# A change to a kernel

A Trainium2 kernel in raw Bass. Each change is traced through the code before it is run; then its result is given, and at the end why.

## The inputs

From the reference program:

~~~python
kernel_name = 'mk_decoder_postln_d2_seqx_r8_702ef8'
~~~

The reference program's inputs, by name, type and shape:

~~~text
x: float32 [16, 100, 128]
ctx_1024: float32 [16, 1444, 128]
_lenS2: int32 [16]
L0_attn_decay: float32 [128]
L0_attn_Wr: float32 [128, 128]
L0_attn_br: float32 [128]
L0_attn_Wg: float32 [128, 128]
L0_attn_bg: float32 [128]
L0_attn_Wo: float32 [128, 128]
L0_attn_bo: float32 [128]
L0_attn_ln_w: float32 [128]
L0_attn_ln_b: float32 [128]
L0_xattn_Wq: float32 [128, 1024]
L0_xattn_Wk: float32 [128, 1024]
L0_xattn_Wv: float32 [128, 1024]
L0_xattn_Wo: float32 [1024, 128]
L0_xattn_q_norm_w: float32 [64]
L0_xattn_k_norm_w: float32 [64]
L0_ffn_router_weight: float32 [8, 128]
L0_ffn_router_bias: float32 [8]
L0_ffn_gate_up_proj: float32 [8, 128, 512]
L0_ffn_gate_up_bias: float32 [8, 512]
L0_ffn_down_proj: float32 [8, 256, 128]
L0_ffn_down_bias: float32 [8, 128]
L1_attn_Wq: float32 [128, 128]
L1_attn_bq: float32 [128]
L1_attn_Wk: float32 [128, 128]
L1_attn_bk: float32 [128]
L1_attn_Wv: float32 [128, 128]
L1_attn_bv: float32 [128]
L1_attn_Wo: float32 [128, 128]
L1_attn_bo: float32 [128]
L1_xattn_Wq: float32 [16, 128, 8]
L1_xattn_bq: float32 [16, 8]
L1_xattn_Wk: float32 [16, 128, 8]
L1_xattn_bk: float32 [16, 8]
L1_xattn_Wv: float32 [16, 128, 8]
L1_xattn_bv: float32 [16, 8]
L1_xattn_Wo: float32 [128, 128]
L1_xattn_bo: float32 [128]
L1_ffn_gate_w: float32 [128, 8]
L1_ffn_gate_b: float32 [8]
L1_ffn_W1: float32 [8, 128, 512]
L1_ffn_b1: float32 [8, 512]
L1_ffn_W2: float32 [8, 512, 128]
L1_ffn_b2: float32 [8, 128]
~~~

## The kernel

This version passes the check below. Parts that the changes do not touch are left out, as marked.

~~~python
from contextlib import ExitStack
import concourse.bass as bass
from concourse import mybir
ALU = mybir.AluOpType
ACT = mybir.ActivationFunctionType
F32 = mybir.dt.float32
BF16 = mybir.dt.bfloat16
F32R = mybir.dt.float32r
I32 = mybir.dt.int32
AX_X = mybir.AxisListType.X
B, L, D = 16, 100, 128
T = B * L
S = 1444
CH = 12
# ... lines 15 to 22 left out
STACK = 3 * 4 * HD1
# ... lines 24 to 28 left out
def off(c):
    return SP_FULL * c + min(c, S % CH)
# ... lines 31 to 320 left out
def cross_attention_0(nc, k, ctxT_d, ctxN_d, x, xT, wq, wkq, wvo, ctx_in, ctx_high, ctx_low, wk_high, wk_low, ahead):
    NS = 2 * CH
    with Net(nc) as n:
# ... lines 324 to 346 left out
        ring = n.ps("ring", 4)
# ... lines 348 to 373 left out
        s_exp = n.sem("s_exp")
# ... lines 375 to 379 left out
        ITEMS = NS + 2
        TAIL_STEP, DEN_STEP = 3, 15
        TAIL_ITEM, DEN_ITEM = TAIL_STEP, DEN_STEP + 1
        item_of = [s + (s >= TAIL_STEP) + (s >= DEN_STEP) for s in range(NS)]
# ... lines 384 to 387 left out
        norms_at = [[] for s in range(NS)]
        for i in range(NS):
            norms_at[FIRST_NORM + i * 3 // 4].append(i)
        def unit(b, i):
            if isinstance(b, int) and b >= B - 1 and i > 0 or isinstance(b, int) and b >= B:
                return UNITS * B + (1 if b == B - 1 else 2)  - 1
            return UNITS * (b + 1) + i - 1
        def twice(b, i):
            return 3 if isinstance(b, int) and b == -1 and i == 8 else 1
        before = [("q", 1), ("q", 2)] + [("k", s) for s in range(8)] + [("t", 3), ("t", 4)]
        for s in range(8, NS):
# ... lines 399 to 401 left out
        def norm_bank(j, s):
            return pvb if isinstance(j, int) and j == 0 and s % 2 else knb
        block = n.ctx.enter_context(nc.Block())
        @block.sync
        def _(sp):
# ... lines 407 to 420 left out
            with sp.Fori(0, (B - 2) // 2) as i:
                for u in range(2):
                    sp.wait_ge(s_ctx_low, 2 * i + u + 1)
                    load_turned(2 * i + u + 2)
                    sp.wait_ge(s_pv, NS * (2 * i + u + 1))
# ... lines 426 to 434 left out
        def _(pe):
            def key_norm_unit(j, u, s):
                c = s // 2
                if not (isinstance(j, int) and j == 0):
                    pe.wait_ge(s_sq, NS * j + s)
                elif s >= 2:
                    pe.wait_ge(s_sq, s - 1)
                at, heads = slice(off(c), off(c) + rows(c)), slice(512 * (s % 2), 512 * (s % 2) + 512)
# ... lines 443 to 446 left out
            def qbank(b, i):
                if not (isinstance(b, int) and b == -1 and i == 1):
# ... lines 449 to 476 left out
            def slot(b, i):
                if not (isinstance(b, int) and b == 0 and i < 2):
                    pe.wait_ge(s_free, ITEMS * b + i - 1)
                return 2 * (i % 2)
            def den_item(b, i, half, done):
                r = slot(b, i)
                pe.wait_ge(s_acc, done)
                for a in range(2):
                    t = pe.matmul(ring[:, r + a, 0:4 * L], k["ones"][0:SP_MAX, :],
                                  acc[half][:, a * 4 * L:(a + 1) * 4 * L], start=True, stop=True)
                t.then_inc(s_item, 1)
            def score(b, u, s):
# ... lines 489 to 492 left out
                for a in range(2):
                    at = slice(off(c), off(c) + rows(c))
                    heads = slice(half * HALF + a * 4 * L, half * HALF + (a + 1) * 4 * L)
                    dst = ring[0:rows(c), r + a, 0:4 * L]
# ... lines 497 to 499 left out
                t.then_inc(s_item, 2 if isinstance(b, int) and b == 0 and s == TAIL_STEP - 1 else 1)
            def weigh(b, u, s):
                c = s % CH
                if c == 0 and not (isinstance(b, int) and b == 0 and s == 0):
                    pe.wait_ge(s_oraw, 2 * b + s // CH)
                pe.wait_ge(s_exp, NS * b + s + 1)
# ... lines 506 to 510 left out
            def batch(b, u, nth, prep=True, tail=True):
                for s in range(NS):
                    if s == TAIL_STEP and tail:
                        den_item(b, TAIL_ITEM, 1, NS * b)
                    if s == DEN_STEP:
                        den_item(b, DEN_ITEM, 0, NS * b + CH)
# ... lines 517 to 524 left out
                    elif tail:
                        weigh(b - 1, 1 - u, NS - LAG + s)
# ... lines 527 to 545 left out
            for s in range(NS - LAG, NS):
                weigh(B - 1, 1, s)
            den_item(B, 0, 1, NS * B)
            out_unit(B, 0, 1, 2 * B)
        @block.scalar
        def _(act):
            def keep_high(j, u):
                act.wait_ge(s_ctx_in, 16 * j)
                if not (isinstance(j, int) and j < 2):
# ... lines 555 to 560 left out
            def square(j, s):
                r = rows(s // 2)
                act.wait_ge(s_kn, NS * j + s + 1)
                if not (isinstance(j, int) and j == 0 and s < 2):
                    act.wait_ge(s_ss, NS * j + s - 1)
# ... lines 566 to 570 left out
            def key_root(j):
                act.wait_ge(s_ss, NS * (j + 1))
                act.activation(ksd[:, :, :].rearrange("p c h -> p (c h)"), kss[:, :, :].rearrange("p c h -> p (c h)"),
                               ACT.Sqrt, bias=k["eps"][0:SP_MAX, 0:1], scale=1.0 / HD0).then_inc(s_ksd, 1)
            def batch(b, u, nth, prep=True, tail=True):
                for s in range(NS):
# ... lines 577 to 583 left out
                    act.activation(p[s % 4][0:r, :], p[s % 4][0:r, :], ACT.Exp,
                                   bias=bias[u][0:r, c:c + 1]).then_inc(s_exp, 1)
# ... lines 586 to 605 left out
        def _(pool):
# ... lines 607 to 610 left out
            def take_tokens(j):
                if not (isinstance(j, int) and j == 0):
# ... lines 613 to 617 left out
            def batch(b, u, nth, prep=True, tail=True):
                for s in range(NS):
# ... lines 620 to 629 left out
                    if c == 1:
                        if not (isinstance(b, int) and b == 0):
                            pool.wait_ge(s_item, ITEMS * b + TAIL_ITEM + 1 if half else ITEMS * (b - 1) + DEN_ITEM + 1)
                        pool.wait_ge(s_exp, NS * b + s + 1)
                        pool.tensor_tensor(acc[half][0:r, :], p[(s - 1) % 4][0:r, :], p[s % 4][0:r, :],
                                           ALU.add).then_inc(s_acc, 2)
                    else:
                        pool.wait_ge(s_exp, NS * b + s + 1)
                        pool.wait_ge(s_acc, NS * b + s)
# ... lines 639 to 644 left out
        def _(dve):
            def sum_squares(j, s):
                r = rows(s // 2)
                dve.wait_ge(s_sq, NS * j + s + 1)
# ... lines 649 to 682 left out
            def scale_scores(b, u, s):
# ... lines 684 to 688 left out
                if not (isinstance(b, int) and b == 0 and s < 4):
                    dve.wait_ge(s_pv, NS * b + s - 3)
                    dve.wait_ge(s_acc, NS * b + s - 3)
                scale = krs[u][0:r, c, 8 * half:8 * half + 8].rearrange("p (a h) -> p a h", a=2)
                dve.tensor_tensor(p[s % 4][0:r, :].rearrange("p (a h l) -> p a h l", a=2, h=4),
                                  ring[0:r, 2 * (i % 2):2 * (i % 2) + 2, 0:4 * L].rearrange("p a (h l) -> p a h l", h=4),
                                  scale.unsqueeze(3).to_broadcast([r, 2, 4, L]), ALU.mult)\
                   .then_inc(s_free, 2 if isinstance(b, int) and b == 0 and s == TAIL_STEP - 1 else 1)
            def take_bias(j, u):
                if not (isinstance(j, int) and j < 2):
                    dve.wait_ge(s_exp, NS * (j - 1))
                dve.tensor_scalar(bias[u][:, :], k["mask_bias"][:, bass.ds(j, 1), :].rearrange("p b c -> p (b c)"),
                                  0.0, None, ALU.add).then_inc(s_bias, 1)
            def take_sums(b, half):
                dve.wait_ge(s_pv, NS * b + CH * (half + 1))
                dve.tensor_copy(oraw[:, :].rearrange("p (a n) -> p a n", a=2), pvb[:, :, 0:4 * L]).then_inc(s_oraw, 1)
            def take_softmax_sums(b, i):
                dve.wait_ge(s_item, ITEMS * b + i + 1)
                r = 2 * (i % 2)
                dve.tensor_copy(rden[:, :].rearrange("p (a n) -> p a n", a=2), ring[:, r:r + 2, 0:4 * L])\
# ... lines 709 to 717 left out
            def batch(b, u, nth, prep=True, tail=True):
                for s in range(NS):
# ... lines 720 to 879 left out
def experts(nc, tag, k, x, x_high, x_low, w_high, w_low, b_up, w_down, b_downT, shareT, pick, gated):
# ... lines 881 to 883 left out
    with Net(nc) as n:
# ... lines 885 to 904 left out
        SLOTS = 4 // products
# ... lines 906 to 912 left out
        def first(g, e=0, m=1):
            return isinstance(g, int) and g == 0 and e < m
        @block.tensor
        def _(pe):
# ... lines 917 to 921 left out
            def ups(g, e):
                for j in range(chunks):
                    u = chunks * e + j
                    if not first(g, u, SLOTS):
                        if gated:
                            pe.wait_ge(s_gate, U * g + u + 1 - SLOTS)
                            pe.wait_ge(s_up, U * g + u + 1 - SLOTS)
                        else:
                            pe.wait_ge(s_hid, U * g + u + 1 - SLOTS)
                    for v in range(products):
                        dst = banks[:, products * (u % SLOTS) + v, 0:N]
# ... lines 933 to 1204 left out
def cross_attention_1(nc, k, ctxT_d, x, xT, ahead):
    NS = 2 * CH
    SLOTS = 3
    LAG = 2
    TILES = -(-HEADS * L // D)
    THIRDS = [(off(0), off(4)), (off(4), off(8)), (off(8), S)]
    with Net(nc) as n:
# ... lines 1212 to 1214 left out
        kstack = [n.sb(f"c1_kstack{u}", [D, 4, S], F32R) for u in range(2)]
# ... lines 1216 to 1218 left out
        qbias = n.sb("c1_qbias", [STACK, 4])
        qall = n.sb("c1_qall", [STACK, 4, L])
        qparts = n.sb("c1_qparts", [STACK, 4, L], F32R)
        qstack = [n.sb(f"c1_qstack{u}", [STACK + 1, TILES * D], F32R) for u in range(2)]
# ... lines 1223 to 1231 left out
        ring = n.ps("c1_ring", SLOTS)
        pvb = n.ps("c1_pvb", 1)
        denb = n.ps("c1_denb", 1)
        aux = n.ps("c1_aux", SLOTS)
# ... lines 1236 to 1248 left out
        s_score = n.sem("c1_s_score")
        s_exp = n.sem("c1_s_exp")
# ... lines 1251 to 1257 left out
        def unit(b, i):
            if isinstance(b, int) and b >= B - 1:
                return UNITS * B + b - (B - 1)
            return UNITS * (b + 1) + i
        def twice(b, i):
            return 2 if isinstance(b, int) and b <= 0 and i == TAIL - 1 else 1
# ... lines 1264 to 1274 left out
            batch(B - 1, 1, 0, prep=False)
        def planned(s, prep, tail):
            for i in plan.get(s, []):
                if tail if i == TAIL else prep:
                    yield i
        @block.sync
        def _(sp):
            def load(b, u):
                sp.dma_start(ctxT[u][:, :], ctxT_d[bass.ds(b, 1), :, :].rearrange("b d s -> (b d) s"))\
                  .then_inc(s_ctx[u], 16)
            def stack_keys(b, u):
                sp.wait_ge(s_ufree, unit(b - 1, 3))
                for g in range(4):
                    for part, src in enumerate((khigh, khigh, klow)):
                        sp.dma_start(kstack[u][32 * part:32 * part + 32, g, :].bitcast(F32),
                                     src[32 * g:32 * g + 32, :].bitcast(F32)).then_inc(s_stack, 16)
            def send_row(b, u):
                sp.wait_ge(s_ufree, unit(b - 1, TURN) + 1)
                sp.dma_start(qstack[u][STACK:STACK + 1, :].bitcast(F32).rearrange("a (t p) -> a t p", t=TILES),
                             neg[:, :].bitcast(F32)).then_inc(s_row, 16)
            load(0, 0)
            load(1, 1)
            stack_keys(0, 0)
            for dst, src in ahead:
                sp.dma_start(dst, src).then_inc(s_ahead, 16)
            send_row(0, 0)
            with sp.Fori(0, (B - 2) // 2) as i:
                for u in range(2):
                    b = 2 * i + u
                    sp.wait_ge(s_unit, unit(b - 1, TAIL))
                    load(b + 2, u)
                    stack_keys(b + 1, 1 - u)
                    send_row(b + 1, 1 - u)
            stack_keys(B - 1, 1)
            send_row(B - 1, 1)
            sp.wait_ge(s_ahead, 16 * len(ahead))
        @block.tensor
        def _(pe):
            def do(b, u, i):
                before = unit(b, i)
                last = isinstance(b, int) and b >= B - 1
                if last:
                    pe.wait_ge(s_ufree, before)
                elif not (isinstance(b, int) and b == -1 and i < SLOTS):
                    pe.wait_ge(s_ufree, before + 1 - SLOTS)
                bank = i % SLOTS
                if i < 3:
                    lo, hi = THIRDS[i]
                    t = pe.matmul(aux[:, bank, 0:hi - lo], k["wk2"][:, :], ctxT[u][:, lo:hi], start=True, stop=True)
                elif i == 3:
                    tokens = xT[:, bass.ds((b + 1) * L, L)]
                    for g in range(4):
                        pe.matmul(aux[0:STACK, bank, g * L:(g + 1) * L], k["wq2_thrice"][:, g, :], tokens,
                                  start=True, stop=True)
                    t = pe.matmul(aux[:, bank, 4 * L:5 * L], k["wq2"][:, :], tokens, start=True, stop=True)
                elif i < TAIL:
                    for a in range(4):
                        c = 4 * (i - 4) + a
                        t = pe.matmul(aux[0:rows(c), bank, a * D:(a + 1) * D], ctxT[u][:, off(c):off(c) + rows(c)],
                                      k["wv2"][:, :], start=True, stop=True)
                elif i == TAIL:
                    pe.wait_ge(s_cat, b)
                    t = pe.matmul(aux[0:L, bank, 0:D], cat[:, :], k["wo2T"][:, :], start=True, stop=True)
                elif i < TURN:
                    t_, part = (i - MAXIMA) // 3, (i - MAXIMA) % 3
                    lo, hi = THIRDS[part]
                    if i == MAXIMA:
                        pe.wait_ge(s_k16, b + 2)
                        pe.wait_ge(s_q16, b + 2)
                    m = min(D, HEADS * L - t_ * D)
                    t = pe.matmul(aux[0:m, bank, 0:hi - lo], q16[:, t_ * D:t_ * D + m], k16[:, lo:hi],
                                  start=True, stop=True)
                else:
                    pe.wait_ge(s_neg, b + 2)
                    t = pe.transpose(aux[0:TILES, bank, 0:D], negmx[:, :], k["ident"][:, :])
                t.then_inc(s_unit, twice(b, i))
            def score(b, u, s):
                half, c = s // CH, s % CH
                r = rows(c)
                if s == 0:
# ... lines 1355 to 1366 stand in the diff
                if c == 0 and not (isinstance(b, int) and b == 0):
                    pe.wait_ge(s_take, 2 * b + half - 1)
                pe.wait_ge(s_exp, 2 * (NS * b + s + 1))
                st, sp_ = c == 0, c == CH - 1
                for a in range(2):
                    g = 2 * half + a
                    pe.matmul(pvb[32 * g:32 * g + 32, 0, 0:4 * L], v[u][0:r, c, 32 * g:32 * g + 32],
                              p[s % 4][0:r, a * 4 * L:(a + 1) * 4 * L], start=st, stop=sp_)
                for a in range(2):
                    q = (2 * half + a + 2) % 4
                    t = pe.matmul(denb[32 * q:32 * q + 32, 0, 0:4 * L], k["ones"][0:r, 0:32],
                                  p[s % 4][0:r, a * 4 * L:(a + 1) * 4 * L], start=st, stop=sp_)
                t.then_inc(s_pv, 1)
            def batch(b, u, nth, prep=True, tail=True):
                if prep:
                    pe.wait_ge(s_ctx[1 - u], 16 * nth)
                for s in range(NS):
                    units = list(planned(s, prep, tail))
                    first = max(0, len(units) - 2)
                    for i in units[:first]:
                        do(b, 1 - u, i)
                    score(b, u, s)
                    for i in units[first:first + 1]:
                        do(b, 1 - u, i)
                    if s >= LAG:
                        weigh(b, u, s - LAG)
                    elif tail:
                        weigh(b - 1, 1 - u, NS - LAG + s)
                    for i in units[first + 1:]:
                        do(b, 1 - u, i)
            pe.wait_ge(s_ctx[0], 16)
            for i in first_plan:
                do(-1, 0, i)
            pe.wait_ge(s_ones, 2)
            batches(pe, batch)
            for s in range(NS - LAG, NS):
                weigh(B - 1, 1, s)
            do(B, 0, TAIL)
        @block.scalar
        def _(act):
            def keep_high(b, i):
                if i == 0 and not (isinstance(b, int) and b == -1):
                    act.wait_ge(s_stack, 12 * 16 * (b + 1))
                    act.wait_ge(s_k16, b + 1)
                lo, hi = THIRDS[i]
                act.wait_ge(s_unit, unit(b, i) + 1)
                act.activation(khigh[:, lo:hi], aux[:, i % SLOTS, 0:hi - lo], ACT.Identity,
                               bias=k["bk2"][:, 0:1]).then_inc(s_high, 1)
            def keep_high_queries(b):
                act.wait_ge(s_ufree, unit(b, 3) + 1)
                if not (isinstance(b, int) and b == -1):
                    act.wait_ge(s_qstack, b + 1)
                act.activation(qparts[:, :, :], qall[:, :, :], ACT.Copy).then_inc(s_qhigh, 1)
            def narrow(b):
                act.wait_ge(s_ufree, unit(b, 3))
                act.wait_ge(s_high, 3 * (b + 2))
                act.activation(k16[:, :], khigh[:, :].bitcast(F32), ACT.Copy).then_inc(s_k16, 1)
            def batch(b, u, nth, prep=True, tail=True):
                for s in range(NS):
# ... lines 1426 to 1433 stand in the diff
                        keep_high(b, s)
                    if prep and s == 2:
                        keep_high_queries(b)
                        narrow(b)
            for i in range(3):
                keep_high(-1, i)
            keep_high_queries(-1)
            narrow(-1)
            batches(act, batch)
        @block.gpsimd
        def _(pool):
            def stack_queries(b, u):
                pool.wait_ge(s_ufree, unit(b, 3) + 1)
                if not (isinstance(b, int) and b == -1):
                    pool.wait_ge(s_neg, b + 1)
                pool.tensor_tensor(q16[:, :].rearrange("p (h l) -> p h l", h=HEADS), over_heads(k["head_of"][:, :], L),
                                   qT[:, :].unsqueeze(1).to_broadcast([D, HEADS, L]), ALU.mult).then_inc(s_q16, 1)
                pool.wait_ge(s_qhigh, b + 2)
                pool.wait_ge(s_q16, b + 2)
                low = slice(32, 64)
                pool.tensor_tensor(qparts[low, :, :], qall[low, :, :], qparts[low, :, :].bitcast(F32),
                                   ALU.subtract).then_inc(s_qlow, 1)
                pool.wait_ge(s_qlow, b + 2)
                for g in range(4):
                    t = pool.tensor_tensor(
                        qstack[u][0:STACK, 4 * g * L:4 * (g + 1) * L].rearrange("p (h l) -> p h l", h=4),
                        over_heads(k["head_in_four"][0:STACK, :], L),
                        qparts[:, g, :].bitcast(F32).unsqueeze(1).to_broadcast([STACK, 4, L]), ALU.mult)
                t.then_inc(s_qstack, 1)
            def batch(b, u, nth, prep=True, tail=True):
                if prep:
                    stack_queries(b, 1 - u)
            def set_ones(u):
                pool.memset(kstack[u][STACK:STACK + 1, :, :].bitcast(F32), 1.0).then_inc(s_ones, 1)
            set_ones(0)
            pool.wait_ge(s_ones, 1)
            stack_queries(-1, 0)
            pool.wait_ge(s_qstack, 1)
            set_ones(1)
            batches(pool, batch)
        @block.vector
        def _(dve):
            def take(b, u, i):
                dve.wait_ge(s_unit, unit(b, i) + 1)
                bank = aux[:, i % SLOTS, :]
                j = b + 1
                if i < 3:
                    lo, hi = THIRDS[i]
                    dve.wait_ge(s_high, 3 * j + i + 1)
                    dve.scalar_tensor_tensor(out=klow[:, lo:hi], in0=bank[:, 0:hi - lo], scalar=k["bk2"][:, 0:1],
                                             in1=khigh[:, lo:hi].bitcast(F32), op0=ALU.add,
                                             op1=ALU.subtract).then_inc(s_ufree, 1)
                elif i == 3:
                    if not (isinstance(b, int) and b == -1):
                        dve.wait_ge(s_q16, j)
                        dve.wait_ge(s_qlow, j)
                    dve.tensor_scalar(qT[:, :], bank[:, 4 * L:5 * L], k["bq2"][:, 0:1], HD1 ** -0.5, ALU.add, ALU.mult)
                    dve.scalar_tensor_tensor(out=qall[:, :, :], in0=bank[0:STACK, 0:4 * L].rearrange("p (g l) -> p g l", g=4),
                                             scalar=HD1 ** -0.5, in1=over_heads(qbias[:, :], L), op0=ALU.mult,
                                             op1=ALU.add).then_inc(s_ufree, 1)
                elif i < TAIL:
                    c = 4 * (i - 4)
                    r = rows(c)
                    dve.tensor_copy(v[u][0:r, c:c + 4, :].rearrange("p c d -> p (c d)"), bank[0:r, :])\
                       .then_inc(s_ufree, twice(b, i))
                elif i == TAIL:
                    xb = x[:, bass.ds(b - 1, 1), :].rearrange("l b d -> l (b d)")
                    dve.tensor_tensor(xb, xb, bank[0:L, 0:D], ALU.add).then_inc(s_ufree, 1)
                elif i < TURN:
                    t_, part = (i - MAXIMA) // 3, (i - MAXIMA) % 3
                    lo, hi = THIRDS[part]
                    m = min(D, HEADS * L - t_ * D)
                    dve.tensor_reduce(mx[0:m, t_, part:part + 1], bank[0:m, 0:hi - lo], AX_X,
                                      ALU.max).then_inc(s_ufree, 1)
                    if i == TURN - 1:
                        dve.wait_ge(s_ufree, unit(b, i) + 1)
                        dve.tensor_reduce(negmx[:, :], mx[:, :, :], AX_X, ALU.max, negate=True).then_inc(s_neg, 1)
                else:
                    if not (isinstance(b, int) and b == -1):
                        dve.wait_ge(s_row, 16 * j)
                    dve.tensor_copy(neg[:, :], bank[0:TILES, 0:D]).then_inc(s_ufree, 1)
            def take_half(b, half):
                lo = 64 * half
                for dst, src, at in ((own, pvb, lo), (own_den, denb, 64 - lo)):
                    dve.wait_ge(s_pv, NS * b + CH * (half + 1))
# ... lines 1519 to 1533 left out
            def batch(b, u, nth, prep=True, tail=True):
                for s in range(NS):
# ... lines 1536 to 1557 left out
def decoder(nc, a, out):
    with Net(nc) as n:
# ... lines 1560 to 1592 left out
        k["wq2_thrice"] = load("wq2_thrice", [D, 4, STACK])
        k["bq2_thrice"] = load("bq2_thrice", [STACK, 4])
# ... lines 1595 to 1746 left out
~~~

## The check

Each version is built for the chip and then run in the instruction-level simulator with its race detector on. The run must end, and the outputs must be finite and agree with the reference within bounds. A version can fail by a data race, a semaphore race, a deadlock, NaN or inf, wrong values, a read of memory that it has not written, or a refusal by the build. The simulator fills memory that was never written with NaN and refuses most reads of bytes that still belong to an earlier tile.

## Change 1, to the kernel above

~~~diff
--- before.py
+++ after.py
@@ -1355,12 +1355,13 @@
                     pe.wait_ge(s_row, 16 * (b + 1))
                     pe.wait_ge(s_stack, 12 * 16 * (b + 1))
                     pe.wait_ge(s_qstack, b + 1)
+                if not (isinstance(b, int) and b == 0 and s < 2):
+                    pe.wait_ge(s_exp, 2 * (NS * b + s) - 1)
                 for a in range(2):
                     g, i = 2 * half + a, 2 * s + a
-                    if not (isinstance(b, int) and b == 0 and i < SLOTS):
-                        pe.wait_ge(s_exp, 2 * NS * b + i + 1 - SLOTS)
-                    pe.matmul(ring[0:r, i % SLOTS, 0:4 * L], kstack[u][0:STACK + 1, g, off(c):off(c) + r],
-                                  qstack[u][:, 4 * g * L:4 * (g + 1) * L], start=True, stop=True).then_inc(s_score, 1)
+                    t = pe.matmul(ring[0:r, i % SLOTS, 0:4 * L], kstack[u][0:STACK + 1, g, off(c):off(c) + r],
+                                  qstack[u][:, 4 * g * L:4 * (g + 1) * L], start=True, stop=True)
+                t.then_inc(s_score, 1)
             def weigh(b, u, s):
                 half, c = s // CH, s % CH
                 r = rows(c)
@@ -1426,8 +1427,8 @@
                     r = rows(s % CH)
                     if not (isinstance(b, int) and b == 0 and s < 4):
                         act.wait_ge(s_pv, NS * b + s - 3)
+                    act.wait_ge(s_score, NS * b + s + 1)
                     for a in range(2):
-                        act.wait_ge(s_score, 2 * (NS * b + s) + a + 1)
                         act.activation(p[s % 4][0:r, a * 4 * L:(a + 1) * 4 * L], ring[0:r, (2 * s + a) % SLOTS, 0:4 * L],
                                        ACT.Exp).then_inc(s_exp, 1)
                     if prep and s < 3:
~~~

### Trace

1. Hunks, in order.
 - Hunk 1, `score` on the tensor queue: the two per-matmul waits on `s_exp` become one wait, `2 * (NS * b + s) - 1`, in front of the pair, skipped for b = 0 and s < 2. The two increments of `s_score` become one, on the second matmul. It touches `ring` banks `i % SLOTS`, with i = 2s + a and SLOTS = 3.
 - Hunk 2, `batch` on the scalar queue: the two waits `2 * (NS * b + s) + a + 1` become one, `NS * b + s + 1`, before the pair. The two `Exp` activations and their `s_exp` increments stay.

2. Count of `s_score`. Step s of batch b is pair number 24b + s, and one increment each brings the semaphore to 24b + s + 1 after it. The scalar queue waits for exactly that: 1 at (0,0), 25 at (1,0), 360 at (14,23) + 1 pair less than the last batch, and 384 at (15,23). The increment rides on matmul a = 1. The Trainium skill's tensor engine page says that matmuls complete in program order, so a = 0 has landed too. No printed line outside these two places waits on `s_score`; some vector lines are left out. The count is consistent.

3. Count of `s_exp`. It still rises by 2 per pair, so `weigh`, with `2 * (NS * b + s + 1)`, keeps its meaning: both halves of `p[s % 4]` are written. Its value at step s is met by activations that step s itself feeds.

4. Could the merged wait stall for ever? At s = 2, b = 0 it asks for 3, meaning i = 0, 1, 2 have been read. The third activation belongs to step 1, a = 0, and needs `s_score` >= 2, posted by step 1 already. At b = 1, s = 0 it asks for 47, which is step 23, a = 0, of batch 0, already issued. For the scalar side, `s_pv >= NS*b + s - 3` is unchanged; at s = 4 it needs one `weigh`, issued at step 2. No cycle arises.

5. Is the merged wait strong enough where it is executed? Bank i % 3 was last used by i - 3, so i needs `s_exp` >= 48b + i - 2. For a = 1 that is 48b + 2s - 1, exactly the new value, and a = 0 needs one less. 48 is divisible by 3, so the rotation crosses batches cleanly. Sample b = 0, s = 2: i = 4, 5 on banks 1 and 2 need readers of i = 1 and 2 done, 3 in all; the wait gives 3. At b = 7, s = 10: need 355, wait 2 * 178 - 1 = 355. At b = 15, s = 23: need 765, wait 765. These close.

6. The skipped trips are b = 0, s = 0 and 1. Step 0 writes i = 0 on bank 0 and i = 1 on bank 1, both fresh. Step 1 writes i = 2 on bank 2, fresh, and i = 3 on bank 3 % 3 = 0. That last is a reuse. The old guard skipped only `i < SLOTS`, so i = 3 waited for `s_exp` >= 1. The new guard `s < 2` skips it too.

7. Does anything else order that write after the activation of i = 0? In `batch`, between score 0 and score 1 come only planned units, since `weigh` for s < LAG is under `elif tail` and would ask for a non-positive `s_exp` at b - 1 = -1. A unit waits on `s_ufree` for the unit three before it. Unit (0,0)'s release follows `keep_high(0, 0)`, which comes after step 0's exps, so only issuing `do(0, 1, 3)` before score 1 would supply an order. Units 0 to 2 wait only on batch -1's releases. The contents of `plan` are left out; with `keep_high(b, s)` spread over steps 0, 1 and 2, nothing printed suggests unit 3 that early. The s == 0 waits on `s_row`, `s_stack`, `s_qstack` come before score 0 and say nothing of exp.

8. The consequence: the activation of i = 0 starts only after i = 1 completes, and reads 400 columns of bank 0 while the tensor queue can go on to i = 2 and i = 3. The PSUM page calls a tensor write beside a scalar read of one bank and quadrant a collision. Same bytes, write after read, unordered.

9. Weighing: semaphore values and liveness hold everywhere, and steady-state bank reuse is covered. One reuse, i = 3 into bank 0 in batch 0, has lost its wait. The race detector should report it at the first batch, before any wrong value is compared. The remaining doubt is an unusually early unit 3 in the unseen plan.

Verdict before the run: it fails with a data race (chance of passing: 5 in 100).

### Result

The version failed with a data race.

~~~text
PsumBankConflict: PSUM bank conflict (core 0): Activation READ(c1_ring) and the earlier PE WRITE(c1_ring) both use PSUM bank 0, partitions 0-31, and nothing orders them: the earlier instruction is PE instruction #5839 and engine Activation is only synchronized with PE instructions through #5836.
Prior Instruction I-7602 :  PE Matmult out=[dt.float32@c1_ring_set:[[1536, 121], [1, 400]]] in=[dt.float32r@c1_qstack0_set+400:[[1664, 97], [1, 400]], dt.float32r@c1_kstack0_set+1565:[[5776, 97], [1, 121]]] start_tensor_calc=True stop_tensor_calc=True tile_size=(128, 128) tile_position=(0, 0)  update:S[c1_s_score]++1
Current Instruction I-9279 : ACT Activation wait:S[c1_s_score]>=1 out=[dt.float32@c1_p0_set:[[800, 121], [1, 400]]] in=[dt.float32@c1_ring_set:[[1536, 121], [1, 400]], 0, 1, 0] func=ActivationFunctionType.Exp  update:S[c1_s_exp]++1
~~~

## Trying a fix

Steps 6 and 7 found it. The offset 1565 = 1444 + 121 and `c1_qstack0_set+400` mark PE #5839 as i = 3, into bank 0; the activation into `c1_p0_set` with `s_score` >= 1 is the reader of i = 0. The guard `s < 2` drops the wait between them.

~~~diff
--- before.py
+++ after.py
@@ -1356,5 +1356,5 @@
                     pe.wait_ge(s_stack, 12 * 16 * (b + 1))
                     pe.wait_ge(s_qstack, b + 1)
-                if not (isinstance(b, int) and b == 0 and s < 2):
+                if not (isinstance(b, int) and b == 0 and s < 1):
                     pe.wait_ge(s_exp, 2 * (NS * b + s) - 1)
                 for a in range(2):
~~~

At b = 0, s = 1 the tensor queue now waits for `s_exp` >= 1, so i = 3 follows the read of i = 0. That read needs only `s_score` >= 1, posted by step 0, so no cycle arises. Step 0 alone skips the wait, where the value would be -1. Later steps keep their exact counts. The small remaining risk is a left-out line that uses `s_score` or a second fault behind the first. Chance of passing: 95 in 100.

The patched version passed the check.

The pass confirms that step 1's wait for `s_exp` >= 1 closes the fault and brings no deadlock in the simulator; the patched version was not run on a chip. The patch cures it and keeps both merges. It gives up one overlap: i = 2, whose bank 2 is fresh, now also waits for the read of i = 0. A wait inside the loop before a = 1 would keep that overlap, but splits the merged wait.

## Why change 1 failed

A new write must follow the last read of the same bank and quadrant, and a wait in front of a group may be skipped only where every write of the group finds its bank and quadrant fresh or is ordered after their last read by something else. The rule is in the code and the message. Before the change, the guard `i < SLOTS`, tested for each matmul, protected these lines.

A chip could be harmed too. The Trainium skill's PSUM page says that a TensorE write at the same time as a ScalarE read in one bank and quadrant raises `PSUM_COLLISION` and mostly gives wrong data; otherwise i = 3 may overwrite unread scores. Not run on a chip.

The trace in hindsight. The forecast before the change was run was right. Steps 6 and 8 decided it.

Step 2 has one false phrase, "360 at (14,23) + 1 pair less than the last batch": 24 * 14 + 23 + 1 = 360 is right, but it is 24 pairs short of 384. Nothing rests on it.

Step 7 rested on the left-out `plan`, which might have placed unit 3 of batch 0 before score 1 and so supplied an order. The first result settles that doubt, since the two accesses were found unordered. The counts of step 5 recompute correctly (355, 765), as does the 47 of step 4. The pass of the patched version bears out the merged `s_score` count and the absence of a deadlock in the simulator.

To carry over. When per-access waits on a ring are merged into one wait per group, recompute the first-trip exemption from the group's last slot index: with three banks and two writes per step, the second step already reuses a bank.
